# A change to a kernel

A Trainium2 kernel in raw Bass. Each change is traced through the code before it is run; then its result is given, and at the end why.

## The inputs

From the reference program:

~~~python
kernel_name = 'mk_recurrent_d2_jaxref_r8_8e7c6c'
~~~

The reference program's inputs, by name, type and shape:

~~~text
L0_attn_x: float32 [1, 2048, 128]
L0_attn_Wq: float32 [128, 128]
L0_attn_bq: float32 [128]
L0_attn_Wk: float32 [128, 128]
L0_attn_bk: float32 [128]
L0_attn_Wv: float32 [128, 128]
L0_attn_bv: float32 [128]
L0_ffn_Wqkv: float32 [384, 128]
L0_ffn_bqkv: float32 [384]
L0_ffn_Wo: float32 [128, 128]
L0_ffn_bo: float32 [128]
L0_ffn_g1: float32 [128]
L0_ffn_be1: float32 [128]
L0_ffn_g2: float32 [128]
L0_ffn_be2: float32 [128]
L0_ffn_Wg: float32 [8, 128]
L0_ffn_W1: float32 [8, 128, 512]
L0_ffn_b1: float32 [8, 512]
L0_ffn_W2: float32 [8, 512, 128]
L0_ffn_b2: float32 [8, 128]
L1_attn_W_qkv: float32 [128, 384]
L1_attn_W_out: float32 [128, 128]
L1_ffn_g1: float32 [128]
L1_ffn_g2: float32 [128]
L1_ffn_Wq: float32 [128, 128]
L1_ffn_Wkc: float32 [32, 128]
L1_ffn_Wvc: float32 [32, 128]
L1_ffn_Wo: float32 [128, 128]
L1_ffn_Wr: float32 [8, 128]
L1_ffn_expert_bias: float32 [8]
L1_ffn_sW1: float32 [128, 128]
L1_ffn_sW2: float32 [128, 128]
L1_ffn_sW3: float32 [128, 128]
L1_ffn_eW1: float32 [8, 128, 128]
L1_ffn_eW2: float32 [8, 128, 128]
L1_ffn_eW3: float32 [8, 128, 128]
~~~

## The kernel

This version passes the check below. Parts that the changes do not touch are left out, as marked.

~~~python
import math
from contextlib import ExitStack
import concourse.bass as bass
from concourse import mybir
P = 128
T = 2048
NT = T // P
D = 128
F32 = mybir.dt.float32
F32R = mybir.dt.float32r
BF16 = mybir.dt.bfloat16
I32 = mybir.dt.int32
# ... lines 13 to 24 left out
NC = T // CS
# ... lines 26 to 34 left out
DM = D // HM
SCM = float(DM) ** -0.5
R_ROWS = 3 * DM
M_ROWS = R_ROWS + 2
# ... lines 39 to 71 left out
EARLY = 9
TG = 4
NG = NT // TG
class Region:
    def __init__(self, tensor, size):
        self.tensor, self.size, self.at = tensor, size, 0
    def reset(self, at=0):
        self.at = at
    def take(self, *shape):
        words = 1
        for d in shape:
            words *= d
        assert self.at + words <= self.size, (self.at, words, self.size)
        a = self.tensor[:, self.at:self.at + words]
        self.at += words
        names = "abcd"[:len(shape)]
        if len(shape) == 1:
            return a
        return a.rearrange(f"p ({' '.join(names)}) -> p {' '.join(names)}", **dict(zip(names, shape)))
# ... lines 91 to 101 left out
def at(a, i):
# ... lines 103 to 106 left out
    return one.rearrange(f"p o {names} -> p (o {names.split()[0]}) {' '.join(names.split()[1:])}")
def over_tiles(tile):
    for i in range(NT):
        tile(i, i % 2, first=i == 0, more=i + 1 < NT)
# ... lines 111 to 123 left out
def cuts(sizes):
    at, found = 0, []
    for n in sizes:
        found.append((at, at + n))
        at += n
    return found
def bass_recurrent_two_layers(nc, A, out):
    with ExitStack() as ctx:
# ... lines 132 to 138 left out
        chunk_sums = nc.dram_tensor("chunk_sums", [NC, 2 * D], F32, kind="Internal").ap()
        region = Region(sb("region", [P, REGION]), REGION)
# ... lines 141 to 160 left out
        before = sb("before", [P, P])
# ... lines 162 to 170 left out
        mv = sb("mv", [P, NT, 2])
        vare = sb("vare", [P, NT])
        mhalf = sb("mhalf", [P, NT])
        rstd = sb("rstd", [P, NT])
# ... lines 175 to 179 left out
        upto = sb("upto", [P, E0, NT])
        scanmask = sb("scanmask", [P, E0, NT])
        cnt_i = sb("cnt_i", [P, E0], I32)
        pad = sb("pad", [P, E0])
        end = sb("end", [P, E0])
        base = sb("base", [P, E0])
        slot_f = sb("slot_f", [P, NT])
        slot = sb("slot", [P, NT], U32)
        wstart = sb("wstart", [P, WINDOWS, E0])
        wcmp = sb("wcmp", [P, WINDOWS, E0])
        wexp_f = sb("wexp_f", [P, WINDOWS])
        wexp = sb("wexp", [P, WINDOWS], I32)
        xg = region.take(GROUP, D)
        overlay = region.at
        prob = region.take(2, T)
        probT = region.take(2, 512)
        rmax = sb("rmax", [P, 2, 4])
        nmax = sb("nmax", [P, NT])
        rsum = sb("rsum", [P, NT, 2])
        bq_col = sb("bq_col", [P, 1])
        rinv = sb("rinv", [P, NT])
        region.reset(overlay)
        xgT = region.take(GROUP, P)
        w1s = region.take(GROUP, F0)
        hT = region.take(GROUP, F0)
        og = sb("og", [P, GROUP, D])
        region.reset(12288)
        gt = region.take(NT, D)
        moe = vfT[:, :].rearrange("p (t d) -> p t d", t=NT)
        yT = xn[:, :, :].rearrange("p t d -> p (t d)")
        wl1 = sb("wl1", [P, 3 * D + D + (D + 2 * DM) + D + E1])
        wq1, wk1, wv1, wout1, wmq, wmo, wr = (wl1[:, a:b] for a, b in cuts([D, D, D, D, D + 2 * DM, D, E1]))
        e13 = sb("e13", [P, ES, 2 * D])
        e2 = sb("e2", [P, ES, D])
        g1_cols = sb("g1_cols", [P, 2])
        rg1_col, rg2_col = g1_cols[:, 0:1], g1_cols[:, 1:2]
        eb_row = sb("eb_row", [P, E1])
        msq = sb("msq", [P, NT])
        rstdq = sb("rstdq", [P, NT])
        shift = sb("shift", [P, NT])
        each_group = [slice(TG * g, TG * (g + 1)) for g in range(NG)]
        region.reset()
        sm = region.take(2, H1, CS)
        p1T = region.take(H1 // 2, P)
        q1T = region.take(T)
        qk = region.take(2, 512)
        region.reset(8192)
        vz = region.take(2, 4 * GC, VZ)
        k4 = region.take(2, GC, HG, CS)
        xsum = region.take(NC)
        xcum = region.take(NC)
        cums = region.take(2, NC)
        mx1 = region.take(2, H1)
        rden = region.take(2 * P)
        kraw = region.take(512)
        region.reset(16384)
        qkv = region.take(NT, D + 2 * DM)
        ka = region.take(NT, M_ROWS)
        crossT = region.take(T)
        qtile2 = region.take(2, HM, M_ROWS)
        o1T = y[:, :, :].rearrange("p t d -> p (t d)")
        region.reset()
# ... lines 242 to 248 left out
        region.reset(6144)
# ... lines 250 to 256 left out
        region.reset(4352)
# ... lines 258 to 269 left out
        region.reset(6144)
# ... lines 271 to 279 left out
        s_x = [sem(f"s_x{g}") for g in range(NG)]
        s_w0 = sem("s_w0"); s_rows0 = sem("s_rows0"); s_wexp = sem("s_wexp")
        s_const = sem("s_const"); s_zero = sem("s_zero"); s_zeroed = sem("s_zeroed")
        dve_step = sem("dve_step"); pool_step = sem("pool_step"); act_step = sem("act_step")
        var_ready = [sem(f"var{n}_ready") for n in range(5)]
        rstd_ready = [sem(f"rstd{n}_ready") for n in range(5)]
# ... lines 286 to 295 left out
        gathered = [sem(f"gathered{g}") for g in range(NG)]
        s_out = sem("s_out"); fin_ready = sem("fin_ready")
        s_w1 = sem("s_w1")
        zn_ready = sem("zn_ready"); z_ready = sem("z_ready"); zs_ready = sem("zs_ready"); xn0_ready = sem("xn0_ready"); g_ready = sem("g_ready"); x1_ready = sem("x1_ready")
# ... lines 300 to 308 left out
        nx_ready = sem("nx_ready"); wmq_ready = sem("wmq_ready"); rstdq_ready = sem("rstdq_ready"); q_high_ready = sem("q_high_ready"); q_low_ready = sem("q_low_ready")
# ... lines 310 to 318 left out
        def window_experts(engine, i):
            _, e = nc.values_load_multi_w_load_instructions(
                wexp[0:1, bass.ds(i * GROUP, GROUP)], engines=(engine,), min_val=0, max_val=E0 - 1,
                skip_runtime_bounds_check_because="wexp is a count of experts, and taken to at most E0 - 1")
            return e
        small = NT // 2
        scores_of = lambda i: ps[:, 4 + (2 * (i % 2) if i < small else 0):8, :].rearrange("p b c -> p (b c)")[:, 0:(i + 1) * P]
        banks_of = lambda i: i // 4 + 1
        scores_before = lambda i: sum(banks_of(n) for n in range(i))
        probs_before = lambda i: i + max(0, i - small)
        prob_flat = prob.rearrange("p a b -> p (a b)")
        prob_of = lambda i: prob_flat[:, i % 4 * (T // 2):][:, 0:(i + 1) * P] if i < small else prob[:, i % 2, 0:(i + 1) * P]
        def bank(n):
            return ps[:, n, :]
        small = NT // 2
        early_order = [("mha", 0), ("mha", 1), ("mha", 2), ("norm", 0), ("mha", 3), ("project", 0), ("norm", 1), ("norm", 2), ("norm", 3)]
        early_order += [("turn_y", g) for g in range(NG)]
        early_order += [("scores", 0), ("scores", 1), ("logits", 0), ("values", 0), ("scores", 2), ("values", 1), ("ranks", 0)]
        for i in range(2, EARLY):
            if i + 1 < EARLY:
                early_order.append(("scores", i + 1))
            early_order.append(("values", i))
        after = {EARLY + 1: [("added", 0), ("added", 1)],
                 EARLY + 2: [("added", 2), ("added", 3)],
# ... lines 343 to 349 stand in the diff
            if i + 2 < NT:
                late_order.append(("scores", i + 2))
            late_order += after.get(i, [])
        attention_fill = {stage: NG + n for n, stage in enumerate(
            b for b in early_order + late_order if b[0] in ("values", "mha", "turn_y", "logits", "ranks"))}
        D_FILLS = dict(zip(
# ... lines 356 to 362 stand in the diff
                  9: [("kaT", 1), ("qkv", 6), ("product", 0), ("product", 1)],
                  10: [("v1", 3), ("qkv", 7)], 11: [("kaT", 2), ("cross", 0), ("product", 2), ("split", 3)],
                  12: [("kaT", 3), ("cross", 1), ("product", 3), ("weighted", 0), ("query_tile", 0), ("query_tile", 1)],
                  13: [("cross", 2), ("query", 0), ("weighted", 1), ("added1", 0)],
                  14: [("cross", 3), ("query", 1), ("weighted", 2), ("added1", 1)], 15: [("weighted", 3), ("added1", 2)]}
        chunk_order = []
        for i in range(NT + 2):
# ... lines 370 to 376 stand in the diff
                chunk_order.append(("chunk_weigh", i - 2))
# ... lines 378 to 383 stand in the diff
                chunk_order.append(("chunk_turn", i - 1))
            chunk_order += more[2:]
            if i >= NT - 1:
                chunk_order += [("max0", u) for u in FIRST_MAXIMA[i - NT + 1]]
        chunk_order.append(("chunk_out", NT - 1))
        drains = dict(turn1=1, k1=1, q1=1, v1=2, qkv=1, kaT=1, cum=1, cross=1, query=1)
        fills = [("turn1", 0), ("q1", 0), ("v1", 0)] + [b for b in chunk_order if b[0] in drains]
        fill_of = {b: n for n, b in enumerate(fills)}
        drained_before, drained_by = {}, {}
        for n, b in enumerate(fills):
            drained_before[b] = drained_by[fills[n - 1]] if n else 0
            drained_by[b] = drained_before[b] + drains[b[0]]
        tokens = lambda g: slice(512 * g, 512 * (g + 1))
        fill_bank = lambda stage, g: {"turn1": 4, "k1": 5, "q1": 6, "v1": 7}[stage] if g == 0 and stage in ("turn1", "k1", "q1", "v1") else 1
        slot_of = lambda m: 4 * (m // 2 % 2) + 2 * (m // 4) + m % 2
        rows = lambda r, n: r.unsqueeze(1).broadcast_to([P, n, D])
        block = ctx.enter_context(nc.Block())
        @block.sync
        def _(sp):
            for g, r in enumerate(each_group):
                sp.dma_start(x[:, r, :], A["x"].rearrange("(t p) d -> p t d", p=P)[:, r, :]).then_inc(s_x[g], 16)
            sp.dma_start(w0[:, :], A["w0"]).then_inc(s_w0, 16)
            sp.dma_start(cols0[:, :], A["cols0"]).then_inc(s_w0, 16)
# ... lines 407 to 443 left out
        def _(pool):
# ... lines 445 to 450 left out
            link(pool.memset(mhalf[:, :], -0.5))
# ... lines 452 to 464 left out
            def inverse_deviation(n, g, eps):
                r = each_group[g]
                pool.wait_ge(var_ready[n], TG * (g + 1))
                link(pool.tensor_scalar(vare[:, r], mv[:, r, 1], eps, None, ALU.add))
                if n < 1:
                    pool.tensor_tensor(rstd[:, r], vare[:, r], mhalf[:, r], ALU.pow).then_inc(rstd_ready[n], 1)
                else:
                    link(pool.tensor_tensor(rstd[:, r], vare[:, r], mhalf[:, r], ALU.pow))
                    link(pool.tensor_tensor(shift[:, r], mv[:, r, 0], rstd[:, r], ALU.mult))
                    pool.tensor_scalar(shift[:, r], shift[:, r], -1.0, None, ALU.mult).then_inc(rstd_ready[n], 1)
            def inverse_root(n, g, eps):
                r = each_group[g]
                pool.wait_ge(var_ready[n], TG * (g + 1))
                link(pool.tensor_tensor(msq[:, r], mv[:, r, 0], mv[:, r, 0], ALU.mult))
                link(pool.tensor_tensor(msq[:, r], msq[:, r], mv[:, r, 1], ALU.add))
                link(pool.tensor_scalar(vare[:, r], msq[:, r], eps, None, ALU.add))
                pool.tensor_tensor(rstd[:, r], vare[:, r], mhalf[:, r], ALU.pow).then_inc(rstd_ready[n], 1)
            for g in range(NG):
                inverse_deviation(0, g, 1e-5)
            pool.wait_ge(s_w0, 48)
            pool.tensor_scalar(bq_col[:, :], cols0[:, 2:3], float(D) ** -0.5, None, ALU.mult).then_inc(bq_ready, 1)
# ... lines 486 to 489 left out
            for g in range(NG):
                inverse_deviation(1, g, 1e-5)
# ... lines 492 to 526 left out
                for t in range(TG * g, TG * (g + 1)):
                    pool.indirect_dma_start(out=moe[:, t, :], out_offset=None, in_=slots_out[:, :],
                                            in_offset=bass.IndirectOffsetOnAxis(ap=slot[:, t:t + 1], axis=0)).then_inc(gathered[g], 16)
            for g in range(NG):
                gather(g)
            pool.wait_ge(s_w1, 80)
            pool.tensor_scalar(wmq, wmq, rg1_col, None, ALU.mult).then_inc(wmq_ready, 1)
            pool.memset(vz[:, :, :, :], 0.0).then_inc(zeros_ready, 1)
            for g in range(NG):
                inverse_deviation(2, g, 1e-5)
            def rows_weighted(g):
                r = each_group[g]
                pool.wait_ge(z_ready, g + 1)
                pool.wait_ge(d_drained, attention_fill["values", TG * g + TG - 1] + 1)
                pool.tensor_tensor(s0[:, r, :], s0[:, r, :], moe[:, r, :], ALU.mult).then_inc(zs_ready, 1)
            def normalised(g):
                pool.wait_ge(rstd_ready[3], g + 1)
                for t in range(TG * g, TG * (g + 1)):
                    pool.tensor_scalar(xn[:, t, :], x[:, t, :], rstd[:, t:t + 1], shift[:, t:t + 1], ALU.mult, ALU.add).then_inc(xn0_ready, 1)
            rows_weighted(0)
            rows_weighted(1)
            inverse_deviation(3, 0, 1e-5)
            normalised(0)
            rows_weighted(2)
# ... lines 551 to 564 stand in the diff
                    pool.wait_ge(s_done, TG * (g - 1))
                for h in range(HG):
                    ins = pool.tensor_scalar(k4[:, g % 2, :, h, :], kraw[:, :].rearrange("p (c s) -> p c s", s=CS), mask4[:, h:h + 1],
                                             None, ALU.mult)
                ins.then_inc(k4_ready, 1)
            def split_keys(g):
                r = each_group[g]
                kv = qkv[:, r, D:D + DM]
                pool.wait_ge(high_ready, g + 1)
                pool.tensor_copy(ka[:, r, 2 * DM:3 * DM], ka[:, r, 0:DM]).then_inc(ka_ready, 1)
                pool.tensor_tensor(ka[:, r, DM:2 * DM].bitcast(F32R), kv, ka[:, r, 0:DM], ALU.subtract).then_inc(ka_ready, 1)
            def cross_product(g):
                pool.wait_ge(f_drained, max(drained_by["cum", 0], drained_by["q1", g]))
                if g >= 2:
                    pool.wait_ge(f_filled, fill_of["cross", g - 2] + 1)
                pool.tensor_tensor(qk[:, g % 2, :].rearrange("p (c s) -> p c s", s=CS),
                                   q1T[:, tokens(g)].rearrange("p (c s) -> p c s", s=CS),
                                   cums[:, 0, GC * g:GC * (g + 1)].unsqueeze(2).broadcast_to([P, GC, CS]), ALU.mult).then_inc(qk_ready, 1)
            def expert_halves(e):
                pool.wait_ge(eh_ready, e + 1)
                pool.tensor_tensor(el[e], e13[:, e, :], eh[e].bitcast(F32), ALU.subtract).then_inc(el_ready, 1)
            def cross_added(g):
                pool.wait_ge(cv_ready, 2 * g + 2)
                pool.wait_ge(n_ready, 2 * g + 2)
                pool.tensor_tensor(o1T[:, tokens(g)], o1T[:, tokens(g)], crossT[:, tokens(g)], ALU.add).then_inc(o1_ready, 1)
            def cross_weighted(g):
                pool.wait_ge(f_drained, drained_by["cross", g])
                c_ = crossT[:, tokens(g)].rearrange("p (c s) -> p c s", s=CS)
                v_ = cums[:, 1, GC * g:GC * (g + 1)].unsqueeze(2).broadcast_to([P, GC, CS])
# ... lines 594 to 600 stand in the diff
            def whole_sum(i, p, first):
                tiles = PIECES[p]
                o = sp[:, p % SUM_RING, :]
                held = lambda t: pm[:, t // 2 % HELD, t % 2 * HM * P:(t % 2 + 1) * HM * P]
                if not (first and p < SUM_RING):
                    pool.wait_ge(round_done, i * NR + p - SUM_RING + 1)
                pool.wait_ge(p_whole, i * NT + tiles[1] + 1)
                ins = pool.tensor_tensor(o, held(tiles[0]), held(tiles[1]), ALU.add)
                if len(tiles) == 3:
                    ins.then_inc(sum_step, 1)
                    pool.wait_ge(sum_step, i * (POOL_PIECES - 1) + p)
                    pool.wait_ge(p_whole, i * NT + tiles[2] + 1)
                    ins = pool.tensor_tensor(o, o, held(tiles[2]), ALU.add)
                ins.then_inc(sum_ready, 1)
            cross_added(NG - 1)
            def low_rows(g):
                pool.wait_ge(xh_ready, g + 1)
                pool.tensor_tensor(xl[g], xnT[:, tokens(g)], xh[g].bitcast(F32), ALU.subtract).then_inc(xl_ready, 1)
            def shared_tile(i, parity, first=False, more=True):
                for p in range(POOL_PIECES):
                    whole_sum(i, p, first)
                if 0 <= i - HALVES_TILE < ES:
                    expert_halves(i - HALVES_TILE)
# ... lines 624 to 629 left out
            def router_exponents(r, n):
                pool.wait_ge(rx_ready, n)
                pool.tensor_tensor(rw[:, r, :], euler[:, :, :], lg1[:, r, :], ALU.pow).then_inc(rpow_ready, 1)
            def weight_exponents(r, n):
                pool.wait_ge(rx_ready, n)
                pool.tensor_tensor(w2nd[:, r], euler[:, 0, 0:TG], w2nd[:, r], ALU.pow).then_inc(rpow_ready, 1)
# ... lines 636 to 638 left out
            inverse_root(4, NG - 1, 1e-6)
# ... lines 640 to 643 left out
            def finish(n, some):
                pool.wait_ge(g1_ready, n + 1)
                pool.tensor_tensor(y[:, some, :], y[:, some, :], s0[:, some, :], ALU.mult).then_inc(prod_ready, 1)
# ... lines 647 to 654 left out
        def _(dve):
            link = Link(dve, dve_step)
            def variances(n, g, src):
# ... lines 658 to 660 left out
                for t in range(TG * g, TG * (g + 1)):
                    dve.bn_aggr(mv[:, t, :], stats[:, t, :]).then_inc(var_ready[n], 1)
            def normalise(n, g, src, dst, ready=None):
                dve.wait_ge(var_ready[n], TG * (g + 1))
                dve.wait_ge(rstd_ready[n], g + 1)
                for t in range(TG * g, TG * (g + 1)):
                    ins = dve.tensor_scalar(dst[:, t, :], src[:, t, :], mv[:, t, 0:1], rstd[:, t:t + 1],
                                            ALU.subtract, ALU.mult)
# ... lines 669 to 677 left out
            for g in range(NG + 2):
                if g < NG:
                    dve.wait_ge(s_x[g], 16)
                    variances(0, g, x)
                if 0 <= g - 1 < NG:
# ... lines 683 to 694 left out
            def norm(g):
                r = each_group[g]
                dve.wait_ge(yn_ready, TG * (g + 1))
                link(dve.tensor_tensor(y[:, r, :], y[:, r, :], rows(g1_row, TG), ALU.mult))
                dve.tensor_tensor(y[:, r, :], y[:, r, :], rows(be1_row, TG), ALU.add).then_inc(y_ready, TG)
            def router(_):
# ... lines 701 to 707 left out
                link(dve.tensor_tensor(lg[:, :, :], lg[:, :, :], down_e[:, :, :], ALU.mult))
# ... lines 709 to 711 left out
            def places(_):
# ... lines 713 to 717 left out
                link(dve.tensor_tensor_scan(fl(upto), fl(scanmask), bank(k % 2)[:, NT * E0:2 * NT * E0], 0.0, ALU.mult, ALU.add))
# ... lines 719 to 725 left out
                link(dve.tensor_tensor_scan(end[:, :], ones[:, 0:E0], pad[:, :], 0.0, ALU.mult, ALU.add))
                link(dve.tensor_tensor(base[:, :], end[:, :], pad[:, :], ALU.subtract))
                link(dve.tensor_tensor(rank[:, :, :], rank[:, :, :], base[:, :].unsqueeze(2).broadcast_to([P, E0, NT]), ALU.add))
                link(dve.tensor_tensor(rank[:, :, :], rank[:, :, :], onehot[:, :, :], ALU.mult))
# ... lines 730 to 748 left out
            def attention_out(i):
# ... lines 750 to 755 left out
                dve.scalar_tensor_tensor(out=s0[:, i, :], in0=bank(k % 2)[:, 0:D], scalar=rinv[:, i:i + 1], in1=bv_row,
                                         op0=ALU.mult, op1=ALU.add).then_inc(d_drained, 1)
            turned_y = lambda g: drain(attention_fill["turn_y", g], yT[:, 512 * g:512 * (g + 1)])
            steps = dict(scores=row_max, values=attention_out, mha=residual, norm=norm, turn_y=turned_y, logits=router, ranks=places)
            for stage, i in early_order:
                if stage in steps:
                    steps[stage](i)
# ... lines 763 to 769 left out
            def mix(i, first=False, more=True):
# ... lines 771 to 777 left out
                if more:
# ... lines 779 to 789 left out
            mix(GROUPS - 1, more=False)
# ... lines 791 to 795 left out
            def gate_inputs(g):
                r = each_group[g]
                dve.wait_ge(zn_ready, TG * (g + 1))
                link(dve.tensor_tensor(moe[:, r, :], moe[:, r, :], rows(g2_row, TG), ALU.mult))
                dve.tensor_tensor(moe[:, r, :], moe[:, r, :], rows(be2_row, TG), ALU.add).then_inc(z_ready, 1)
            def gated(g):
# ... lines 802 to 804 left out
                link(dve.scalar_tensor_tensor(out=moe[:, r, :], in0=gt[:, r, :], scalar=1.0, in1=s0[:, r, :],
                                              op0=ALU.add, op1=ALU.mult))
                dve.scalar_tensor_tensor(out=x[:, r, :], in0=moe[:, r, :], scalar=0.5, in1=x[:, r, :],
                                         op0=ALU.mult, op1=ALU.add).then_inc(x1_ready, 1)
                dve.wait_ge(x1_ready, g + 1)
# ... lines 810 to 813 left out
            def turned1(g):
                drain1("turn1", g, xnT[:, tokens(g)], bank(fill_bank("turn1", g))).then_inc(f_drained, 1)
            def queries1(g):
                drain1("q1", g, q1T[:, tokens(g)], bank(fill_bank("q1", g))).then_inc(f_drained, 1)
            def values1(g):
# ... lines 819 to 822 left out
                drain1("v1", g, vz[CS:P, g % 2, :, :].rearrange("p n (x h d) -> p n x h d", x=3, h=2)[:, :, 0:3:2, 1, :],
                       bank(fill_bank("v1", g))[CS:P, :].rearrange("p (n e d) -> p n e d", e=2, d=D1)).then_inc(f_drained, 1)
            steps = dict(scores=row_max, values=attention_out, added=experts_added, inputs=gate_inputs, gated=gated, turn1=turned1, q1=queries1, v1=values1)
            for stage, i in late_order:
                if stage in steps:
                    steps[stage](i)
            def high_keys(g):
                r = each_group[g]
                dve.wait_ge(f_drained, drained_by["qkv", 2 * g + 1])
                dve.tensor_copy(ka[:, r, 0:DM].bitcast(F32R), qkv[:, r, D:D + DM]).then_inc(high_ready, 1)
            def keys_turned(g):
                drain1("kaT", g, kr[0:M_ROWS, tokens(g)], bank(1)[0:M_ROWS, :]).then_inc(f_drained, 1)
            def chunk_sums(_):
                dve.wait_ge(f_drained, drained_by["turn1", 3])
                link(dve.tensor_reduce(xsum[:, :], xnT[:, :].rearrange("p (c s) -> p c s", s=CS), AX.X, ALU.add))
                link(dve.tensor_scalar(xsum[:, :], xsum[:, :], 1.0 / CS, None, ALU.mult))
                link(dve.tensor_tensor_scan(xcum[:, :], ones[:, 0:NC], xsum[:, :], 0.0, ALU.mult, ALU.add))
                dve.tensor_tensor(xcum[:, :], xcum[:, :], xsum[:, :], ALU.subtract).then_inc(xsum_ready, 1)
            def cumulated(_):
                dve.wait_ge(f_filled, fill_of["cum", 0] + 1)
                link.mark(dve.tensor_copy(cums[:, 0, :], bank(1)[:, 0:NC]))
                link(dve.tensor_scalar(cums[:, 1, :], bank(1)[:, NC:2 * NC], 0.25, None, ALU.mult))
# ... lines 845 to 857 left out
            def chunk_out(i):
# ... lines 859 to 864 left out
                dve.tensor_tensor(o1T[:, (i - 1) * P:(i + 1) * P], parts[:, 0, :], rden[:, :], ALU.mult).then_inc(n_ready, 1)
# ... lines 866 to 870 left out
            def cut_maximum(i, parity):
                high, low = (qtile2[:, parity, :, R_ROWS + n] for n in range(2))
# ... lines 873 to 875 left out
                dve.wait_ge(m_step, i * MSTEPS + 1)
                dve.tensor_copy(high.bitcast(F32R), negm[:, :]).then_inc(m_step, 1)
                dve.wait_ge(m_step, i * MSTEPS + 2)
                dve.tensor_tensor(low.bitcast(F32R), negm[:, :], high, ALU.subtract).then_inc(m_step, 1)
            def last_sum(i):
                dve.wait_ge(round_done, i * NR + NR - SUM_RING)
                dve.wait_ge(p_whole, i * NT + NT)
                dve.tensor_tensor(sp[:, (NR - 1) % SUM_RING, :], pm[:, (PAIRS - 1) % HELD, 0:HM * P],
                                  pm[:, (PAIRS - 1) % HELD, HM * P:2 * HM * P], ALU.add).then_inc(last_sum_ready, 1)
            def shared_out(i):
                dve.wait_ge(o_turned, i + 1)
                if not isinstance(i, int) or i > 0:
                    dve.wait_ge(om_ready, i)
                o4 = bank(7).rearrange("p (h c) -> p h c", h=HM)
                parts = o4[:, :, 0:PARTS * DM].rearrange("p h (g d) -> p h d g", g=PARTS)
                dve.reciprocal(rsm[:, :], o4[:, :, PARTS * DM]).then_inc(om_read, 1)
                dve.tensor_reduce(ol[:, :, :], parts, AX.X, ALU.add).then_inc(om_read, 1)
            def shared_divided(i):
                dve.wait_ge(om_read, OSTEPS * i + 2)
                dst = at(om, i).rearrange("p (h d) -> p h d", h=HM)
                dve.tensor_tensor(dst, ol[:, :, :], rsm[:, :].unsqueeze(2).broadcast_to([P, HM, DM]), ALU.mult).then_inc(om_ready, 1)
            def query_tile(i, parity):
                q = at(qkv, i)[:, 0:D].rearrange("p (h d) -> p h d", h=HM)
# ... lines 899 to 906 stand in the diff
                if stage in steps:
                    steps[stage](i)
            cut_maximum(0, 0)
            chunk_out(NT - 1)
            def residual1(g):
                r = each_group[g]
                dve.wait_ge(mo_filled, g + 1)
                dve.tensor_tensor(xn[:, r, :], bank(7).rearrange("p (t d) -> p t d", t=TG), xn[:, r, :], ALU.add).then_inc(x2_ready, 1)
            def row_stats(g):
                dve.wait_ge(x2_ready, g + 1)
                for t in range(TG * g, TG * (g + 1)):
                    link.mark(dve.bn_stats(stats[:, t, :], xn[:, t, :]))
            def row_spread(g):
                link.wait()
                for t in range(TG * g, TG * (g + 1)):
                    dve.bn_aggr(mv[:, t, :], stats[:, t, :]).then_inc(var_ready[4], 1)
            def logits1(g):
                dve.wait_ge(lg_filled, g + 1)
                dve.tensor_tensor(lg1[:, each_group[g], :], bank(7)[:, 0:TG * E1].rearrange("p (t e) -> p t e", t=TG),
                                  eb_row[:, :].unsqueeze(1).broadcast_to([P, TG, E1]), ALU.add).then_inc(lg_ready, 1)
            def wide(a, r):
                return a[:, r].unsqueeze(2).broadcast_to([P, r.stop - r.start, E1])
            def router_differences(r):
# ... lines 930 to 932 left out
            def shares(r, exponents, n):
                dve.wait_ge(exponents, n)
                link(dve.tensor_reduce(mrow[:, r], rw[:, r, :], AX.X, ALU.add))
                link(dve.reciprocal(mrow[:, r], mrow[:, r]))
                link(dve.tensor_tensor(rw[:, r, :], rw[:, r, :], wide(mrow, r), ALU.mult))
# ... lines 938 to 940 left out
            def first_place(oh, r):
                link(dve.tensor_tensor(oh[:, r, :], oh[:, r, :], down_e[:, r, :], ALU.mult))
                link(dve.tensor_reduce(mrow[:, r], oh[:, r, :], AX.X, ALU.max))
                link(dve.tensor_tensor(oh[:, r, :], down_e[:, r, :], wide(mrow, r), ALU.is_equal))
            def without_first(r):
                link(dve.scalar_tensor_tensor(out=rw[:, r, :], in0=oh1[:, r, :], scalar=-2.0, in1=rw[:, r, :], op0=ALU.mult, op1=ALU.add))
# ... lines 947 to 949 left out
            def both_weights(r, exponents, n):
                dve.wait_ge(exponents, n)
                link(dve.tensor_scalar(w1st[:, r], w2nd[:, r], 1.0, None, ALU.add))
                link(dve.reciprocal(w1st[:, r], w1st[:, r]))
                link(dve.tensor_tensor(w2nd[:, r], w2nd[:, r], w1st[:, r], ALU.mult))
            def combined(r):
                link.mark(dve.tensor_tensor(ctmp[:, r, :], oh1[:, r, :], wide(w1st, r), ALU.mult))
                link(dve.tensor_tensor(oh2[:, r, :], oh2[:, r, :], wide(w2nd, r), ALU.mult))
                link(dve.tensor_tensor(comb[:, r, 1:ES], ctmp[:, r, :], oh2[:, r, :], ALU.add))
            early_rows = slice(0, NT - 2 * TG)
            def shared_tile(i, parity, first=False, more=True):
# ... lines 961 to 999 left out
            def expert_rows(j, e):
# ... lines 1001 to 1005 left out
                dve.tensor_tensor(h1T[:, n_ % 2, :], sg[:, n_ % 2, :], bank(2 * (n_ % 2) + 1), ALU.mult).then_inc(h1T_ready, 1)
            def add_expert(j, e):
# ... lines 1008 to 1010 left out
                for t in range(q_):
# ... lines 1012 to 1015 left out
                    dve.scalar_tensor_tensor(out=a_, in0=bank(4 + n_ % 2)[:, t * P:(t + 1) * P], scalar=c_, in1=a_,
                                             op0=ALU.mult, op1=ALU.add).then_inc(e_read, 1)
            def finish(some):
                dve.wait_ge(g1_ready, NCH + 1)
                link(dve.tensor_tensor(y[:, some, :], y[:, some, :], s0[:, some, :], ALU.mult))
                dve.tensor_tensor(y[:, some, :], y[:, some, :], x[:, some, :], ALU.add).then_inc(last_ready, 1)
            for j in range(NCH):
                for e in range(ES + 1):
# ... lines 1024 to 1031 left out
                    if j == 0 and e == 4:
                        residual1(NG - 1)
                    if j == 0 and e == 5:
                        row_stats(NG - 1)
                    if j == 0 and e == 6:
                        row_spread(NG - 1)
# ... lines 1038 to 1049 left out
                    if j == 1 and e == 4:
                        logits1(NG - 1)
# ... lines 1052 to 1078 left out
        def _(act):
# ... lines 1080 to 1096 left out
            def normalise(n, g, src, dst, ready):
                act.wait_ge(rstd_ready[n], g + 1)
                for t in range(TG * g, TG * (g + 1)):
                    act.activation(dst[:, t, :], src[:, t, :], ACT.Identity, bias=shift[:, t:t + 1],
                                   scale=rstd[:, t:t + 1]).then_inc(ready, 1)
# ... lines 1102 to 1109 left out
            def exponents(i, piece):
# ... lines 1111 to 1129 left out
            def score(i):
                waiting.extend(pieces_of(i))
                if i < 2 or i == EARLY:
                    while waiting:
                        exponents(*waiting.pop(0))
            def value(i):
                blocks = range(0, i + 1, 4)
                turned(i, blocks[:2])
                if waiting:
                    exponents(*waiting.pop(0))
                turned(i, blocks[2:3])
                while waiting:
                    exponents(*waiting.pop(0))
                turned(i, blocks[3:])
            steps = dict(scores=score, values=value)
            for stage, i in early_order:
                if stage in steps:
                    steps[stage](i)
# ... lines 1148 to 1169 left out
            def first_keys(heads):
                act.wait_ge(mask_ready, 1)
                act.wait_ge(k0_filled, 1)
                act.wait_ge(x1_ready, 2)
                for h in heads:
                    ins = act.activation(k4[:, 0, :, h, :], bank(fill_bank("k1", 0)).rearrange("p (c s) -> p c s", s=CS), ACT.Copy,
# ... lines 1176 to 1178 left out
            def keys1(g):
                act.wait_ge(f_filled, fill_of["k1", g] + 1)
# ... lines 1181 to 1183 left out
            def values1(g):
                act.wait_ge(f_filled, fill_of["v1", g] + 1)
# ... lines 1186 to 1189 left out
                act.activation(vz[0:CS, g % 2, :, :].rearrange("p n (x h d) -> p n x h d", x=3, h=2)[:, :, 0:3:2, 0, :],
                               bank(fill_bank("v1", g))[0:CS, :].rearrange("p (n e d) -> p n e d", e=2, d=D1), ACT.Copy).then_inc(f_drained, 1)
            def gate(g):
                r = each_group[g]
                act.wait_ge(z_ready, g + 1)
                act.activation(gt[:, r, :], moe[:, r, :], ACT.Tanh, scale=0.5).then_inc(g_ready, 1)
# ... lines 1196 to 1204 left out
            steps = dict(scores=score, values=late_value, gate=gate, v1=values1,
                         scaled=lambda g: normalise(2, g, moe, moe, zn_ready),
                         xn1=lambda g: normalise(3, g, x, xn, xn_ready))
            for stage, i in late_order:
                if stage in steps:
                    steps[stage](i)
            def projected1(u):
                W3 = D + 2 * DM
                act.wait_ge(rstdq_ready, 1)
                act.wait_ge(f_filled, fill_of["qkv", u] + 1)
                for n in range(2):
                    ins = act.activation(qkv[:, 2 * u + n, :], bank(1)[:, W3 * n:W3 * (n + 1)], ACT.Copy,
                                         scale=rstdq[:, 2 * u + n:2 * u + n + 1])
# ... lines 1218 to 1223 left out
            def chunk_exponents(i):
                act.wait_ge(s_read, i + 1)
                act.activation(sm[:, i % 2, :, :], sm[:, i % 2, :, :], ACT.Exp, scale=SC1).then_inc(p_ready, 1)
            def chunk_turned(i):
# ... lines 1228 to 1231 left out
                if i + 1 < NT:
                    chunk_exponents(i + 1)
            def queries(i, parity, first=False):
# ... lines 1235 to 1237 left out
                act.activation(qm[0:R_ROWS, parity, :], bank(7)[0:R_ROWS, :], ACT.Copy).then_inc(qm_ready, 1)
            def maxima(i, parity):
                act.wait_ge(m_turned, i + 1)
                act.activation(qr[0:M_ROWS, parity, :], bank(7)[0:M_ROWS, :], ACT.Copy).then_inc(mr_ready, 1)
# ... lines 1242 to 1245 left out
                    last = t + 1
                    act.wait_ge(round_done, (i - 1) * NR + round_of(last) + 1)
                    if piece_of(last) < POOL_PIECES:
                        act.wait_ge(sum_ready, (i - 1) * POOL_PIECES + piece_of(last) + 1)
                    else:
                        act.wait_ge(last_sum_ready, i)
                act.activation(pm[:, t // 2, t % 2 * HM * P:(t % 2 + 1) * HM * P], bank(SCORE_BANKS[n % 3]), ACT.Exp,
                               scale=SCM).then_inc(p_whole, 1)
            def sums(i):
                act.wait_ge(round_done, i * NR + NR)
                if not isinstance(i, int) or i > 0:
                    act.wait_ge(o_turned, i)
                act.activation(oT[:, :], bank(6), ACT.Copy).then_inc(oT_ready, 1)
            def query_tile(i, parity, first=False):
                if not first:
                    act.wait_ge(m_turned, i - 1)
                q = at(qkv, i)[:, 0:D].rearrange("p (h d) -> p h d", h=HM)
                act.activation(qtile2[:, parity, :, 0:DM].bitcast(F32R), q, ACT.Copy).then_inc(q_high_ready, 1)
                act.activation(qtile2[:, parity, :, DM:2 * DM].bitcast(F32R), q, ACT.Copy).then_inc(tile_ready, 1)
            def first_queries(i):
                act.wait_ge(f_filled, fill_of["query", i] + 1)
                act.activation(qm[0:R_ROWS, i, :], bank(1)[0:R_ROWS, :], ACT.Copy).then_inc(f_drained, 1)
            act.wait_ge(s_w1, 80)
# ... lines 1269 to 1275 stand in the diff
            act.wait_ge(f_drained, drained_by["query", 1])
            act.sem_inc(qm_ready, 2)
            maxima(0, 0)
            def rows1_projected(g):
                act.wait_ge(s1_filled, g + 1)
                act.activation(s0[:, each_group[g], :].rearrange("p t d -> p (t d)"), bank(7), ACT.Copy).then_inc(s1_ready, 1)
            def outputs_turned(g):
                act.wait_ge(omT_filled, g + 1)
                act.activation(xnT[:, tokens(g)], bank(7), ACT.Copy).then_inc(omT_ready, 1)
            def scaled_rows(g, some):
                act.wait_ge(rstd_ready[4], g + 1)
                act.wait_ge(omT_ready, g + 1)
                for t in some:
                    act.activation(om[:, TG * g + t, :], xn[:, TG * g + t, :], ACT.Copy,
                                   scale=rstd[:, TG * g + t:TG * g + t + 1]).then_inc(nx_ready, 1)
            def rows_turned1(g):
                act.wait_ge(nxT_filled, g + 1)
                act.activation(xnT[:, tokens(g)], bank(7), ACT.Copy, scale=rg2_col).then_inc(nxT_ready, 1)
            def high_rows(g):
                act.wait_ge(nxT_ready, g + 1)
                act.activation(xh[g], xnT[:, tokens(g)], ACT.Copy).then_inc(xh_ready, 1)
            drained = dict(s1=rows1_projected, omT=outputs_turned, nxT=rows_turned1)
            def shared_tile(i, parity, first=False, more=True):
                if still(i, 2):
                    query_tile(i + 2, parity)
                for k in range(PAIRS):
# ... lines 1302 to 1307 left out
                    if k == TURN_SLOT // 2 and more:
# ... lines 1309 to 1332 left out
            for j in range(NCH):
                for e in range(ES):
# ... lines 1335 to 1339 left out
                    if j == 0 and e == 2:
                        outputs_turned(NG - 1)
                    if j == 0 and e in (3, 5):
                        high_rows((e - 1) // 2)
                    if j == 0 and e == 8:
                        scaled_rows(NG - 1, range(TG))
                    if j == 1 and e == 1:
                        rows_turned1(NG - 1)
                    if j == 1 and e == 2:
                        high_rows(NG - 1)
# ... lines 1350 to 1354 left out
        def _(pe):
# ... lines 1356 to 1374 left out
            W = dict(q=w0[:, 0:D], k=w0[:, D:2 * D], v=w0[:, 2 * D:3 * D], vf=w0[:, 3 * D:4 * D], o=w0[:, 4 * D:5 * D])
# ... lines 1376 to 1399 left out
            def logits(_):
                o = d_fill(attention_fill["logits", 0])
                pe.wait_ge(d_drained, attention_fill["turn_y", NG - 1] + 1)
# ... lines 1403 to 1457 left out
            def turn_next(g):
                o = fill("turn1", g)
# ... lines 1460 to 1467 left out
            def keys1(g):
                if g == 0:
                    pe.wait_ge(s_w1, 80)
                    pe.wait_ge(f_drained, drained_by["turn1", 0])
                    pe.matmul(bank(fill_bank("k1", 0)), wk1, xnT[:, tokens(0)], start=True, stop=True).then_inc(k0_filled, 1)
                    return
                pe.matmul(fill("k1", g), wk1, xnT[:, tokens(g)], start=True, stop=True).then_inc(f_filled, 1)
            def queries1(g):
                pe.matmul(fill("q1", g), wq1, xnT[:, tokens(g)], start=True, stop=True).then_inc(f_filled, 1)
            def values1(g):
                o = fill("v1", g)
# ... lines 1479 to 1484 left out
            steps = dict(scores=scores, values=values, mha=mha, project=project, turn_y=turn_y, logits=logits, ranks=ranks)
            for stage, i in early_order:
                if stage in steps:
                    steps[stage](i)
            pe.wait_ge(wexp_ready, 1)
            pe.wait_ge(s_wexp, 64)
            pe.wait_ge(d_drained, attention_fill["values", EARLY - 1] + 1)
            pe.wait_ge(prob_ready, probs_before(EARLY))
# ... lines 1493 to 1515 left out
            def mix(i, first=False, more=True):
# ... lines 1517 to 1524 left out
                if more:
# ... lines 1526 to 1532 left out
            mix(GROUPS - 1, more=False)
            pe.wait_ge(og_ready, GROUPS * GROUP)
            steps = dict(scores=scores, values=values, turn1=turn_next, q1=queries1, v1=values1)
            for stage, i in late_order:
                if stage in steps:
                    steps[stage](i)
# ... lines 1539 to 1550 left out
            def turn_keys(g):
                o = fill("kaT", g)
                pe.wait_ge(ka_ready, 2 * g + 2)
                for t in range(TG):
                    ins = pe.transpose(o[0:M_ROWS, P * t:P * (t + 1)], ka[:, TG * g + t, :], ident[:, :])
                ins.then_inc(f_filled, 1)
            def cumulate(_):
                o = fill("cum", 0)
# ... lines 1559 to 1565 left out
            def chunk_scores(i):
                g, p = i // TG, i % 2
                pe.wait_ge(f_drained, drained_by["q1", g])
                pe.wait_ge(k4_ready, g + 1)
                if i == 1:
                    pe.wait_ge(f_drained, drained_by["v1", 0])
# ... lines 1572 to 1589 left out
            def chunk_turn(i):
# ... lines 1591 to 1597 left out
            def chunk_weigh(i):
                g, o = i // TG, bank(0)
                pe.wait_ge(pT_ready, i + 1)
                pe.wait_ge(f_drained, drained_by["v1", g])
# ... lines 1602 to 1617 left out
            def turn1(k0, src, ready, first):
# ... lines 1619 to 1626 left out
            def seven(drained, count):
                while last_use:
                    pe.wait_ge(*last_use.pop())
                last_use.append((drained, count))
                return bank(7)
            def turn_queries(i, parity, first=False):
# ... lines 1633 to 1635 left out
                for h in range(HM):
                    ins = pe.transpose(bank(7)[0:R_ROWS, P * h:P * (h + 1)], qtile2[:, parity, h, 0:R_ROWS], ident[:, :])
                ins.then_inc(q_turned, 1)
            def turn_maxima(i, parity):
                pe.wait_ge(m_step, 3 * i + 3)
                seven(mr_ready, i + 1)
                for h in range(HM):
                    ins = pe.transpose(bank(7)[0:M_ROWS, P * h:P * (h + 1)], qtile2[:, parity, h, :], ident[:, :])
                ins.then_inc(m_turned, 1)
            def maximum(i, u, parity, first=False):
# ... lines 1646 to 1654 left out
                pe.matmul(bank(FIRST_BANKS[u % 5] if first else MAX_BANKS[(i * MU + u) % 3]), qm[0:R_ROWS, parity, h * P:(h + 1) * P], kr[0:R_ROWS, c:c + 512],
                          start=True, stop=True).then_inc(mx_filled, 1)
            def scores_t(i, t, parity, first):
# ... lines 1658 to 1662 left out
                pe.matmul(bank(SCORE_BANKS[n % 3]), kr[0:M_ROWS, t * P:(t + 1) * P], qr[0:M_ROWS, parity, :],
# ... lines 1664 to 1685 left out
            def first_queries(i):
# ... lines 1687 to 1689 left out
                for h in range(HM):
                    ins = pe.transpose(o[0:R_ROWS, P * h:P * (h + 1)], qtile2[:, i, h, 0:R_ROWS], ident[:, :])
# ... lines 1692 to 1700 left out
            steps = dict(turn1=turn_next, k1=keys1, q1=queries1, v1=values1, qkv=project1, kaT=turn_keys, cum=cumulate, cross=cross,
                         query=first_queries, max0=first_maximum,
                         chunk_scores=chunk_scores, chunk_turn=chunk_turn, chunk_weigh=chunk_weigh)
            for stage, i in chunk_order:
                if stage in steps:
                    steps[stage](i)
# ... lines 1707 to 1739 left out
            prepared = dict(s1=project_rows, omT=turn_outputs, mo=project_outputs, nxT=turn_rows1, lg=logits1)
            def shared_tile(i, parity, first=False, more=True):
                for t in range(NT):
# ... lines 1743 to 1750 left out
                    if t == TURN_SLOT and more:
# ... lines 1752 to 1798 left out
def layouts(np, i):
# ... lines 1800 to 1802 left out
    return dict(
# ... lines 1804 to 1832 left out
~~~

## The check

Each version is built for the chip and then run in the instruction-level simulator with its race detector on. The run must end, and the outputs must be finite and agree with the reference within bounds. A version can fail by a data race, a semaphore race, a deadlock, NaN or inf, wrong values, a read of memory that it has not written, or a refusal by the build. The simulator fills memory that was never written with NaN and refuses most reads of bytes that still belong to an earlier tile.

## Change 1, to the kernel above

~~~diff
--- before.py
+++ after.py
@@ -343,7 +343,7 @@
                  EARLY + 3: [("scaled", 0), ("scaled", 1), ("inputs", 0), ("inputs", 1)],
                  EARLY + 4: [("gate", 0), ("gate", 1), ("scaled", 2), ("scaled", 3), ("gated", 0), ("inputs", 2), ("gated", 1)],
                  EARLY + 5: [("gate", 2), ("turn1", 0), ("inputs", 3), ("gated", 2)],
-                 EARLY + 6: [("q1", 0), ("v1", 0), ("gate", 3), ("gated", 3), ("xn1", 1)]}
+                 EARLY + 6: [("q1", 0), ("v1", 0), ("gate", 3), ("xn1", 1), ("xn1", 2)]}
         late_order = [("scores", EARLY), ("scores", EARLY + 1)]
         for i in range(EARLY, NT):
             late_order.append(("values", i))
@@ -356,7 +356,8 @@
             ("xnT", "attention"),
             (a for a, _ in cuts([4, len(attention_fill)]))))
         A_FILLS = dict(zip(("proj", "turn"), (a for a, _ in cuts([16, sum(i // 4 + 1 for i in range(NT))]))))
-        beside = {0: [("turn1", 1), ("xn1", 2)], 1: [("k1", 1), ("q1", 1), ("expand", 1), ("xn1", 3)], 2: [("v1", 1), ("turn1", 2)],
+        beside = {0: [("turn1", 1)], 1: [("k1", 1), ("q1", 1), ("exponents", 0), ("expand", 1), ("gated", 3)],
+                  2: [("v1", 1), ("turn1", 2), ("xn1", 3)],
                   3: [("turn1", 3), ("qkv", 0), ("qkv", 1)], 4: [("k1", 2), ("q1", 2), ("expand", 2), ("split", 0), ("xsum", 0)],
                   5: [("qkv", 2), ("qkv", 3)], 6: [("v1", 2), ("kaT", 0), ("split", 1)], 7: [("qkv", 4), ("qkv", 5)],
                   8: [("k1", 3), ("q1", 3), ("expand", 3), ("cum", 0), ("split", 2)],
@@ -370,7 +371,7 @@
             more = beside.get(i, [])
             if i < NT:
                 chunk_order.append(("chunk_scores", i))
-            chunk_order += more[0:1]
+            chunk_order += more[0:1] if i else []
             if i < NT:
                 chunk_order.append(("chunk_max", i))
             if i >= 2:
@@ -378,6 +379,8 @@
             chunk_order += more[1:2]
             if i < NT:
                 chunk_order.append(("chunk_difference", i))
+            if i == 0:
+                chunk_order += more
             if 2 <= i <= NT:
                 chunk_order.append(("chunk_out", i - 2))
             if 1 <= i <= NT:
@@ -551,14 +554,6 @@
             inverse_deviation(3, 1, 1e-5)
             inverse_deviation(3, 2, 1e-5)
             rows_weighted(3)
-            inverse_deviation(3, 3, 1e-5)
-            pool.wait_ge(rstd_ready[3], NG)
-            link(pool.tensor_tensor(msq[:, :], mv[:, :, 1], rstd[:, :], ALU.mult))
-            link(pool.tensor_tensor(msq[:, :], msq[:, :], rstd[:, :], ALU.mult))
-            link(pool.tensor_scalar(msq[:, :], msq[:, :], 1e-6, None, ALU.add))
-            pool.tensor_tensor(rstdq[:, :], msq[:, :], mhalf[:, :], ALU.pow).then_inc(rstdq_ready, 1)
-            pool.wait_ge(x1_ready, NG)
-            link(pool.memset(ka[:, :, R_ROWS:M_ROWS], 1.0))
             def expand_keys(g):
                 pool.wait_ge(f_drained, drained_by["k1", g])
                 if g >= 2:
@@ -594,7 +589,16 @@
                 pool.tensor_tensor(c_, c_, v_, ALU.mult).then_inc(cv_ready, 1)
                 pool.wait_ge(cv_ready, 2 * g + 1)
                 pool.tensor_tensor(c_, c_, v_, ALU.add).then_inc(cv_ready, 1)
-            steps = dict(expand=expand_keys, split=split_keys, product=cross_product, weighted=cross_weighted, added1=cross_added)
+            def rows_normalised(g):
+                inverse_deviation(3, g, 1e-5)
+                pool.wait_ge(rstd_ready[3], NG)
+                link(pool.tensor_tensor(msq[:, :], mv[:, :, 1], rstd[:, :], ALU.mult))
+                link(pool.tensor_tensor(msq[:, :], msq[:, :], rstd[:, :], ALU.mult))
+                link(pool.tensor_scalar(msq[:, :], msq[:, :], 1e-6, None, ALU.add))
+                pool.tensor_tensor(rstdq[:, :], msq[:, :], mhalf[:, :], ALU.pow).then_inc(rstdq_ready, 1)
+                pool.wait_ge(x1_ready, NG)
+                link(pool.memset(ka[:, :, R_ROWS:M_ROWS], 1.0))
+            steps = dict(gated=rows_normalised, expand=expand_keys, split=split_keys, product=cross_product, weighted=cross_weighted, added1=cross_added)
             for stage, i in chunk_order:
                 if stage in steps:
                     steps[stage](i)
@@ -899,8 +903,7 @@
                 dve.wait_ge(q_high_ready, i + 1)
                 dve.tensor_tensor(qtile2[:, parity, :, 2 * DM:3 * DM].bitcast(F32R), q, qtile2[:, parity, :, 0:DM],
                                   ALU.subtract).then_inc(q_low_ready, 1)
-            dve.wait_ge(x1_ready, NG)
-            steps = dict(turn1=turned1, q1=queries1, v1=values1, split=high_keys, kaT=keys_turned, xsum=chunk_sums, cum=cumulated,
+            steps = dict(gated=gated, turn1=turned1, q1=queries1, v1=values1, split=high_keys, kaT=keys_turned, xsum=chunk_sums, cum=cumulated,
                          chunk_max=chunk_max, chunk_difference=chunk_difference, chunk_out=chunk_out,
                          query_tile=lambda i: query_tile(i, i % 2), max0=lambda u: maximum(0, u))
             for stage, i in chunk_order[:-1]:
@@ -1269,7 +1272,7 @@
             steps = dict(k1=keys1, v1=values1, qkv=projected1, cross=cross, query=first_queries,
                          xn1=lambda g: normalise(3, g, x, xn, xn_ready),
                          query_tile=lambda i: query_tile(i, i, first=True),
-                         chunk_scores=lambda i: chunk_exponents(0) if i == 0 else None, chunk_turn=chunk_turned)
+                         exponents=chunk_exponents, chunk_turn=chunk_turned)
             for stage, i in chunk_order:
                 if stage in steps:
                     steps[stage](i)
~~~

### Trace

1. The diff, hunk by hunk.
 a. `after[EARLY + 6]`: ("gated", 3) leaves `late_order`; ("xn1", 2) joins ("xn1", 1).
 b. `beside`: 0 keeps ("turn1", 1); 1 gains ("exponents", 0) and ("gated", 3); ("xn1", 3) moves to 2.
 c. At i = 0 the first `more[0:1]` is suppressed.
 d. At i = 0 `more` is appended after ("chunk_difference", 0).
 e. Pool: `inverse_deviation(3, 3, ...)`, the `rstdq` chain, the `x1_ready` wait and the `ka` memset leave the straight line.
 f. They return as `rows_normalised`, run at ("gated", 3).
 g. DVE: `dve.wait_ge(x1_ready, NG)` goes; `gated` enters the chunk steps.
 h. ACT: `chunk_exponents(0)` moves from ("chunk_scores", 0) to ("exponents", 0).

2. Unrolling `chunk_order`. At i = 0: chunk_scores 0, chunk_max 0, an empty `more[1:2]`, chunk_difference 0, turn1 1, and an empty `more[2:]`. The single entry is issued once, with no duplicate in `fills`.
 At i = 1: chunk_scores 1, k1 1, chunk_max 1, q1 1, chunk_difference 1, then under `if 1 <= i <= NT:` comes `chunk_order.append(("chunk_turn", i - 1))`, which is chunk_turn 0. Only afterwards does `chunk_order += more[2:]` give exponents 0, expand 1, gated 3.
 At i = 2: chunk_scores 2, v1 1, chunk_max 2, chunk_weigh 0, turn1 2, chunk_difference 2, chunk_out 0, chunk_turn 1, xn1 3. At i = 17 `beside` has no entry, so nothing new arises at the end.

3. Are the normalised rows ready for each turn? ACT issues xn1 1 and xn1 2 in `late_order`, and xn1 3 at i = 2, before turn1 3 at i = 3. `normalise` waits `rstd_ready[3]` at g + 1, so xn1 2 needs 3. Pool still issues `inverse_deviation(3, 2, ...)` before the chunk loop. xn1 3 needs 4, which comes from `rows_normalised(3)`. The order of these producers is consistent.

4. `rows_normalised(3)` on Pool. `inverse_deviation(3, 3, ...)` waits `var_ready[3]` at 16, then the chain waits `rstd_ready[3]` at 4. `link` closes the intermediate products, and the last `pow` raises `rstdq_ready`. `projected1` waits `rstdq_ready` at 1 and first runs at i = 3. The `ka` memset precedes split 0 at i = 4 on Pool. No early reader appears here. The line raising `var_ready[3]` (810 to 813) is left out.

5. Which waits left Pool's path? `pool.wait_ge(x1_ready, NG)` used to stand before every `expand_keys`. Now expand 1 precedes gated 3, and its printed wait is `pool.wait_ge(f_drained, drained_by["k1", g])`; the `s_done` wait is for g >= 2. Its destination is `k4[:, 1]`.
 `gt` starts at word 12288 and holds 16 * 128 = 2048 words, to 14336; tiles 12 to 15 occupy 13824 to 14336.
 `CS`, `GC`, `HG` and `VZ` are defined in omitted lines. Printed shapes suggest CS = 64, since `vz` is split at CS and `bank` at P, so NC = 32 and GC = 8. A 512-word bank viewed as 4 * GC groups of 2 * D1 gives D1 = 8 and VZ = 48. `vz` is then 2 * 32 * 48 = 3072 words, 8192 to 11264. With HG = 4, `k4` is 2 * 8 * 4 * 64 = 4096 words, 11264 to 15360, and parity 1 starts at 13312.
 That covers the `gt` tiles which `gated(3)` still reads through `in0=gt[:, r, :]`. The guard `act.wait_ge(x1_ready, 2)` in `first_keys` fits this layout, since parity 0 ends at 13312, after `gt` tile 7. So a probable unordered Pool write against a DVE read exists, resting on inferred constants.

6. Can ACT get through i = 1? Its order is keys1(1) for k1 1, then `chunk_turned(0)`, then `chunk_exponents(0)`. The old table ran `chunk_exponents(0)` at chunk_scores 0, ahead of everything in the loop.
 `chunk_exponents(0)` waits `s_read` at 1 and is the instruction that turns `sm[:, 0, :, :]` into exponentials, with `.then_inc(p_ready, 1)`.
 `chunk_turned(0)` ends with `if i + 1 < NT: chunk_exponents(i + 1)`, so it issues chunk 1's exponentials, never chunk 0's. Its lines 1228 to 1231 are left out, as are the lines of PE's `chunk_turn`. The names printed fix their roles: PE's `chunk_turn` transposes the exponentials announced by `p_ready`, and ACT drains the result, announced by `pT_ready` to `chunk_weigh`, which waits `pT_ready` at i + 1.

7. Following the semaphores for trip 0. `p_ready` is 0 when PE reaches chunk_turn 0. The first raise in ACT's program order now lies in `chunk_exponents(1)` at the tail of `chunk_turned(0)`, followed by `chunk_exponents(0)`. Both stand behind ACT's drain of PE's chunk-0 transposes. PE cannot produce those before `p_ready` reaches 1. The Trainium skill states that ACT's queue is strict FIFO, so the later exponential cannot overtake the waiting drain.
 The cycle is: ACT's drain of turn 0 waits for PE's turn 0; PE's turn 0 waits for the exponentials of chunk 0; those stand behind ACT's drain.

8. Could another engine raise `p_ready`? The printed increment is only on ACT in `chunk_exponents`. DVE's chunk steps lead to `s_read`, which feeds that instruction rather than replaces it. The steps dictionary has no other `chunk_scores` entry on ACT. Nothing else breaks the cycle.

9. Does a later trip rescue it? At i = 2, chunk_turn 1 and chunk_weigh 0 come after the blocked instructions on both PE and ACT. ACT's xn1 3 is never reached, so turn1 3 starves too.

10. Removed DVE wait. `gated` itself contains `dve.wait_ge(x1_ready, g + 1)`, here 4, so DVE still sees all four before later steps. Earlier DVE chunk steps at i = 0 and 1 do not print a use of `x` tiles 12 to 15, so this removal alone breaks nothing printed.

11. Weighing. The k4 and gt overlap of step 5 is likely, but depends on derived constants and on when the detector reports it; it may be flagged before the engines stop. The cycle of steps 6 and 7 holds on every schedule, given only that the turn consumes chunk 0's exponentials. The forecast is that PE and ACT wait on each other at chunk_turn 0 and the run never ends, with the step 5 race as the chief alternative.

Verdict before the run: it deadlocks (chance of passing: 4 in 100).

### Result

The version failed with a data race.

~~~text
RaceCondition: Single-core race (core 0)
READ(region) without proper synchronization with prior op WRITE(region) which is Pool instruction #140, but this READ is only synchronized with Pool instructions through #139.
Prior Instruction I-412 :  PL TensorScalarPtr wait:S[f_drained]>=6 out=[dt.float32@region_set+13312:[[23872, 128], [256, 8], [1, 64]]] in=[dt.float32@region_set+15776:[[23872, 128], [1, 512]], dt.float32@mask4_set:[[4, 128], [1, 1]]] op0=AluOpType.mult reverse0=False op1=AluOpType.bypass reverse1=False apply_transpose=False is_tensor_scalar_addr=False is_scalar_tensor_tensor=False is_tensor_tensor_scan=False negate_second_output=False 
Current Instruction I-1924 : DVE TensorScalarPtr wait:S[zs_ready]>=4 out=[dt.float32@region_set+7680:[[23872, 128], [1, 512]]] in=[dt.float32@region_set+13824:[[23872, 128], [1, 512]], 1, dt.float32@s0_set+1536:[[2048, 128], [1, 512]]] op0=AluOpType.add reverse0=False op1=AluOpType.mult reverse1=False apply_transpose=False is_tensor_scalar_addr=False is_scalar_tensor_tensor=True is_tensor_tensor_scan=False negate_second_output=False  update:S[dve_step]++1
~~~

## Why change 1 failed

Another version passed the same check. Against the failing version:

~~~diff
--- before.py
+++ after.py
@@ -203,8 +203,7 @@
         w1s = region.take(GROUP, F0)
         hT = region.take(GROUP, F0)
         og = sb("og", [P, GROUP, D])
-        region.reset(12288)
-        gt = region.take(NT, D)
+        gt = y[:, :, :]
         moe = vfT[:, :].rearrange("p (t d) -> p t d", t=NT)
         yT = xn[:, :, :].rearrange("p t d -> p (t d)")
         wl1 = sb("wl1", [P, 3 * D + D + (D + 2 * DM) + D + E1])
@@ -356,7 +355,7 @@
             ("xnT", "attention"),
             (a for a, _ in cuts([4, len(attention_fill)]))))
         A_FILLS = dict(zip(("proj", "turn"), (a for a, _ in cuts([16, sum(i // 4 + 1 for i in range(NT))]))))
-        beside = {0: [("turn1", 1)], 1: [("k1", 1), ("q1", 1), ("exponents", 0), ("expand", 1), ("gated", 3)],
+        beside = {0: [("turn1", 1)], 1: [("k1", 1), ("q1", 1), ("expand", 1), ("gated", 3)],
                   2: [("v1", 1), ("turn1", 2), ("xn1", 3)],
                   3: [("turn1", 3), ("qkv", 0), ("qkv", 1)], 4: [("k1", 2), ("q1", 2), ("expand", 2), ("split", 0), ("xsum", 0)],
                   5: [("qkv", 2), ("qkv", 3)], 6: [("v1", 2), ("kaT", 0), ("split", 1)], 7: [("qkv", 4), ("qkv", 5)],
@@ -377,6 +376,8 @@
             if i >= 2:
                 chunk_order.append(("chunk_weigh", i - 2))
             chunk_order += more[1:2]
+            if i == 1:
+                chunk_order.append(("exponents", 0))
             if i < NT:
                 chunk_order.append(("chunk_difference", i))
             if i == 0:
~~~

In change 1, ("expand", 1) stands before ("gated", 3), and `pool.wait_ge(x1_ready, NG)` moved behind it into `rows_normalised`. `expand_keys(1)` keeps only `pool.wait_ge(f_drained, drained_by["k1", g])`. That count is 6: turn1 0, q1 0 and v1 0 give 1 + 1 + 2 = 4, then turn1 1 and k1 1, matching `wait:S[f_drained]>=6`.

I-412 writes head 0 of `k4[:, 1]` from word 13312, 8 runs of 64 words, 256 apart. Runs 2 and 3 start at 13824 and 14080. I-1924, in `gated(3)`, reads `gt` tiles 12 to 15, words 13824 to 14335. DVE's `zs_ready>=4` comes from `rows_weighted(3)`, likely Pool #139, just ahead of I-412 (#140). Nothing holds I-412 until that read.

The deciding rule is the message's: a read must be synchronized with the earlier write. The repair's `gt = y[:, :, :]` moves `gt` to `y`, whose allocation is not printed but which also holds `o1T`, written while `k4` is in use, so this overlap is gone: a cure.

A chip would be harmed: the Trainium skill's big-picture page calls unsynced concurrent access to the same memory a real hazard, and the keys can replace gate values before DVE reads them. Before change 1, the Pool wait for `x1_ready` at NG preceded every `expand_keys`, so all four `gated` reads were over.

The trace in hindsight. Step 5 found the exact pair, and the message confirms its constants. Step 11 went wrong: it put the cycle first because the race "depends on derived constants and on when the detector reports it". Nobody traced which instructions precede the stall.

The printed `chunk_order` shows it. PE issues turn1 1, k1 1 and q1 1 before ("chunk_turn", 0), and ACT drains k1 1 before `chunk_turned(0)`. So `f_drained` reaches 6 and Pool writes. On DVE, ("gated", 3) precedes ("chunk_out", 0), and its `zs_ready` count comes from Pool's straight line. The blocked turn is a step of PE and ACT only, so neither access, on Pool or on DVE, is held by it.

Steps 6 to 8 state a cycle that likely exists, since the second and third hunks put ("exponents", 0) before chunk_turn 0, but its hang was not run. The passing version does not have it.

To carry over. When a change reorders steps over reused memory and also creates a cycle, list what each engine issues before the stall: an unordered pair ahead of it can be reported first. When a wait moves behind a write, check every reader of the overlaid bytes.
